# A change to a kernel

A Trainium2 kernel in Tile for eight cores. Each change is traced through the code before it is run; then its result is given, and at the end why.

## The inputs

From the reference program:

~~~python
kernel_name = 'mk_seq_postln_d1_jaxref_r4_f37549'
~~~

The reference program's inputs, by name, type and shape, before any split over the cores:

~~~text
L0_attn_y_all: bfloat16 [8, 2048, 256]
L0_attn_Wq: bfloat16 [256, 256]
L0_attn_bq: bfloat16 [256]
L0_attn_Wk: bfloat16 [256, 256]
L0_attn_bk: bfloat16 [256]
L0_attn_Wv: bfloat16 [256, 256]
L0_attn_bv: bfloat16 [256]
L0_attn_Wo: bfloat16 [256, 256]
L0_attn_bo: bfloat16 [256]
L0_ffn_w_gate: bfloat16 [704, 256]
L0_ffn_w_up: bfloat16 [704, 256]
L0_ffn_w_down: bfloat16 [256, 704]
~~~

## The kernel

This version passes the check below.

~~~python
from concourse import mybir
import concourse.bass as bass
from concourse.libnrt import PhysicalAddress, get_dma_mask_from_physical, logical_to_physical_core_id
from concourse.masks import make_identity
A = mybir.AluOpType
AF = mybir.ActivationFunctionType
AX = mybir.AxisListType
BF = mybir.dt.bfloat16
F32 = mybir.dt.float32
F16 = mybir.dt.float16
U16 = mybir.dt.uint16
PSUM = bass.MemoryType.PSUM
P = 128
T = 2048
H = 256
I = 704
NT = T // P
CH = 512
NCH = T // CH
MAGIC = 1.5 * 2.0**32
SHIFT = -30.0
LMIN, LMAX = 1e-32, 1e36
S14 = 2.0**14
GROUP = [list(range(8))]
class Buf:
    def __init__(self, pool, shape, dtype, tag):
        self.pool, self.shape, self.dtype, self.tag = pool, shape, dtype, tag
        self.tile = None
    @property
    def t(self):
        if self.tile is None:
            self.tile = self.pool.tile(self.shape, self.dtype, name="ps_" + self.tag, tag=self.tag)
        return self.tile
class Plan:
    def __init__(self):
        self.ops, self.task = [], None
    def op(self, alts, r=(), w=(), tab=None, ready=0):
        self.ops.append(dict(alts=alts, r=list(r), w=list(w), tab=tab, ready=ready, task=self.task))
        return len(self.ops) - 1
    def emit(self, order):
        for x in order.split() if order else map(str, range(len(self.ops))):
            i, _, a = x.partition(".")
            self.ops[int(i)]["alts"][int(a or 0)][2]()
VIA_ACT = {(0, 0), (1, 0), (2, 0), (3, 0), (4, 0), (5, 0), (6, 0), (7, 0), (8, 0), (9, 0), (10, 0), (11, 0), (12, 0), (13, 0), (14, 0), (15, 0)}
ORDER = """
0 2 1 3 6 4 7 8 5 10 9 11 19 15 12 16 17 13 41 20 14 18 30 31 22 21 42 47 26 23 43 32 48 37 44 27 39 24 38 25 33 122 28 29 40 72 123 34 45 49 46 73 50
78 35 124 203 74 36 51 75 52 125 60 79 76 204 80 77 81 53 82 61 55 62 83 84 56.1 85 54 64 57 63 58 86 59 97 65 68 98 99 103 100 69 66 126 101 67 87 70
104 102 71 105 88 106 129 127 89 131 128 107 205 90 108 91 133 206 109 130 110 92 135 111 134 93 132 94 149 112 137 113 136 114 95 150 156 115 96 116
151 139 138 117 152 118 153 119 157 140 154 141 158 155 159 160 120 142 145 161 176 162 163 121 177 143 144 146 183 164 178 179 184 180 147 165 207
148 181 166 185 182 186 167 187 210 208 168 212 209 188 366 169 189 170 190 211 214 191 368 171 192 172 234 193 213 173 194 235 215 236 195 242 174
237 196 238 243 197 175 239 216 198 240 199 244 241 217 200 263 245 246 264 247 218 248 249 250 251 201 219 265 252 271 266 267 272 202 268 253 220
269 254 270 273 255 221 292 256 274 257 275 258 222 276 259 277 294 260 223 293 278 295 296 279 224 280 281 261 225 297 262.1 305 282 226 283 298 284
227 306 285 286 307 228 287 229 230 288 299 308 289 231 300 301 309 302 370 310 303 232 233 290 311 327 304 291 312 328 313 314 329 315 330 316 336
331 317 332 337 333 318 338 334 319 339 335 320 340 321 367 341 371 322 369.1 388 342 323 343 389 324 358 344 390 359 345 360 372 392 346 361 373 325
393 362 413 347 363 326 374 391 364 365 375 348 394 349 376 417 414 350 415 377 418 435 351 395 378 436 352 396 353 397 416.1 379 354 398 380 355 419
437 399 381 420 400 438 356 382 439 357 421 383 422 384 401 670 385 440 423 460 402 441 386 424 387 464 442 425 461 403 462 671 443 465 444 463 482
404 445 426 483 405 446 406 427 466 407 467 486 447 484 428 485 487 468 469 408 488 448 409 429 507 449 470 410 411 511 430 471 508 431 489 432 509
450 512 472 510 490 513 529 451 491 533 433 530 452 492 453 434 473 454 514 531 474 455 554 412 493 515 532 456 494 475 516 534 517 555 556 535 457
476 495 458 518 558 477 496 536 519 576 559 557 537 497 538 577 478 560 578 479 539 520 480 498 580 481 540 499 561 521 541 601 459 581 579 522 562
602 563 603 500 582 501 542 523 605 564 502 543 524 565 623 525 503 583 526 606 544 504 624 527 604 505 566 584 528 607 625 585 627 545 586 648 628
546 587 547 608 567 548 649 588 568 626 609 629 650 569 610 506 630 549 651.1 550 589 570 652 611 590 551 552 571 672 612 572 653 631 573 632 591 654
613 673 674 633 676 655 574 697 592 677 634 575 614 593 656 635 675 698 657 615 553 678 658 699 701 594 679 595 616 702 659 596 680 700 597 660 636
681 617 722 637 682 618 683 598 723 619 638 703 599 724 620 704 684 661 726 639 662 705 640 706 727 621 725 685 641 707 622 642 728 686 663 643 708
729 644 709 600 687 664 730 665 731 645 710 666 688 646 667 732 711 689 668 733 690 669 734 712 691 735 713 692 714 736 715 716 647 693 717 694 737
718 695 719 738 720 739 740 741 742 743 744 745 696 721 746
"""
def input_shard_spec():
    return {"L0_attn_y_all": (("core_a", "core_b", "hbm"), None, None)}
def kernel(tc, ins, outs):
    nc = tc.nc
    v, act, pool, pe, sp = nc.vector, nc.scalar, nc.gpsimd, nc.tensor, nc.sync
    y_in = ins["L0_attn_y_all"]
    out = outs[0]
    from contextlib import ExitStack
    with ExitStack() as es:
        cp = es.enter_context(tc.tile_pool(name="const", bufs=1))
        wk = cp
        ps_s = es.enter_context(tc.tile_pool(name="ps_s", bufs=2, space=PSUM))
        ps_o = es.enter_context(tc.tile_pool(name="ps_o", bufs=2, space=PSUM))
        ps_m = es.enter_context(tc.tile_pool(name="ps_m", bufs=2, space=PSUM))
        wq = cp.tile([P, 2, H], BF, name="wq")
        wkk = cp.tile([P, 2, H], BF, name="wkk")
        wv = cp.tile([P, 2, H], BF, name="wv")
        wo = cp.tile([P, 2, H], BF, name="wo")
        xs = [cp.tile([P, 4, H], BF, name=f"x{c}") for c in range(NCH)]
        xd = y_in[0].rearrange("(t p) h -> p t h", p=P)
        bq = cp.tile([P, 2], BF, name="bq")
        bv = cp.tile([P, 2], BF, name="bv")
        bo = cp.tile([1, H], BF, name="bo")
        sp.dma_start(out=wkk[:], in_=ins["L0_attn_Wk"][:, :].rearrange("(k p) d -> p k d", p=P))
        act.dma_start(out=wq[:], in_=ins["L0_attn_Wq"][:, :].rearrange("(k p) d -> p k d", p=P))
        sp.dma_start(out=xs[0][:], in_=xd[:, 0:4, :])
        with nc.allow_non_contiguous_dma(reason="tiny bias vectors"):
            act.dma_start(out=bq[:], in_=ins["L0_attn_bq"][:].rearrange("(k p) -> p k", p=P))
        act.dma_start(out=wv[:], in_=ins["L0_attn_Wv"][:, :].rearrange("(k p) d -> p k d", p=P))
        sp.dma_start(out=wo[:], in_=ins["L0_attn_Wo"][:, :].rearrange("(k p) d -> p k d", p=P))
        sp.dma_start(out=xs[1][:], in_=xd[:, 4:8, :])
        with nc.allow_non_contiguous_dma(reason="tiny bias vectors"):
            sp.dma_start(out=bv[:], in_=ins["L0_attn_bv"][:].rearrange("(k p) -> p k", p=P))
        sp.dma_start(out=bo[:], in_=ins["L0_attn_bo"][:].rearrange("(o h) -> o h", o=1))
        sp.dma_start(out=xs[2][:], in_=xd[:, 8:12, :])
        sp.dma_start(out=xs[3][:], in_=xd[:, 12:16, :])
        warm = cp.tile([P, CH], BF, name="warm")
        v.memset(warm[:], 0.0)
        ident = cp.tile([P, P], BF, name="ident")
        make_identity(nc, ident[:])
        ones1 = cp.tile([1, P], BF, name="ones1")
        v.memset(ones1[:], 1.0)
        nhalf = cp.tile([P, 16], F32, name="nhalf")
        v.memset(nhalf[:], -0.5)
        pw = ps_s.tile([P, 2, CH], F32, name="ps_s", tag="s")
        for i in range(7):
            pe.matmul(pw[:, 0, :], lhsT=warm[:, 0:P], rhs=warm[:], start=True, stop=True)
        pid = pool.partition_id()
        wgu = cp.tile([88, 2, H], BF, name="wgu")
        wd = cp.tile([32, I], BF, name="wd")
        for g, nm in enumerate(("L0_ffn_w_gate", "L0_ffn_w_up")):
            src = ins[nm][:, :].rearrange("(b w) h -> w b h", w=16)
            for q in range(2):
                pool.dma_start(out=wgu[44 * q : 44 * q + 44, g, :], in_=src[bass.ds(pid * 2 + q, 1), :, :])
        srcd = ins["L0_ffn_w_down"][:, :].rearrange("(b w) i -> w b i", w=16)
        for q in range(2):
            pool.dma_start(out=wd[16 * q : 16 * q + 16, :], in_=srcd[bass.ds(pid * 2 + q, 1), :, :])
        plan = [Plan()]
        def op(*args, **kw):
            return plan[0].op(*args, **kw)
        def task(*name):
            plan[0].task = name
        def bs():
            return Buf(ps_s, [P, 2, CH], F32, "s")
        def bo_(shape):
            return Buf(ps_o, shape, F32, "o")
        def bm(shape, dt=BF):
            return Buf(ps_m, shape, dt, "m")
        def flat(ap):
            return ap.rearrange("p a b -> p (a b)")
        def evac(o, i, n, r, w):
            return op([("ACT", 52 + 0.833 * n, lambda: act.copy(o(), i())), ("DVE", 65 + 0.52 * n, lambda: v.tensor_copy(o(), i()))], r=r, w=w)
        def transpose4(w, wname, rdy):
            ps = bm([P, 4, P])
            def f():
                for k in range(2):
                    for c in range(2):
                        pe.transpose(ps.t[:, c * 2 + k, :], w[:, k, c * P : (c + 1) * P], ident[:])
            r = cp.tile([P, 2, H], BF, name=wname)
            op([("PE", 4 * 66, f)], w=[ps], ready=rdy)
            evac(lambda: flat(r[:]), lambda: flat(ps.t[:]), 512, [ps], [wname])
            return r
        def product(lT, lk, r, name, scale, rdy=0):
            ps = bo_([P, 2, H])
            def f():
                for m in range(2):
                    for k in range(2):
                        pe.matmul(ps.t[:, m, :], lhsT=lT[:, k, m * P : (m + 1) * P], rhs=r[:, k, :], start=k == 0, stop=k == 1)
            o = cp.tile([P, 2, H], BF, name=name)
            op([("PE", 530, f)], r=lk, w=[ps], ready=rdy)
            op([("DVE", 598, lambda: v.tensor_scalar(flat(o[:]), flat(ps.t[:]), scale, 0.0, op0=A.mult, op1=A.add)), ("ACT", 540, lambda: act.mul(flat(o[:]), flat(ps.t[:]), scale))], r=[ps], w=[name])
            return o
        xT = [cp.tile([P, 2, CH], BF, name=f"xT{c}") for c in range(NCH)]
        qT = [cp.tile([P, 2, CH], BF, name=f"qT{c}") for c in range(NCH)]
        V = [cp.tile([P, 2, H + 1], BF, name=f"V{c}") for c in range(NT // 2)]
        X_AT = [4700, 6300, 7300, 8100]
        def make_xT(c):
            task("xT", c)
            for k in range(2):
                ps = bm([P, 4, P])
                def f(k=k, ps=ps):
                    for a in range(4):
                        pe.transpose(ps.t[:, a, :], xs[c][:, a, k * P : (k + 1) * P], ident[:])
                op([("PE", 264, f)], w=[ps], ready=X_AT[c])
                evac(lambda k=k: xT[c][:, k, :], lambda ps=ps: flat(ps.t[:]), 512, [ps], [("xT", c, k)])
        def make_qT(c):
            task("qT", c)
            ps = bs()
            def f():
                for m in range(2):
                    for k in range(2):
                        pe.matmul(ps.t[:, m, :], lhsT=M[:, k, m * P : (m + 1) * P], rhs=xT[c][:, k, :], start=k == 0, stop=k == 1)
            op([("PE", 1050, f)], r=["M", ("xT", c, 0), ("xT", c, 1)], w=[ps])
            for m in range(2):
                op(
                    [
                        ("ACT", 571, lambda m=m: act.activation(qT[c][:, m, :], ps.t[:, m, :], AF.Identity, bias=cq[:, m : m + 1])),
                        ("DVE", 658, lambda m=m: v.tensor_scalar(qT[c][:, m, :], ps.t[:, m, :], cq[:, m : m + 1], 0.0, op0=A.add, op1=A.add)),
                    ],
                    r=[ps, "cq"],
                    w=[("qT", c, m)],
                )
        def make_V(c):
            task("V", c)
            ps = bo_([P, 2, H])
            xc = 2 * c // 4
            def f():
                for a in range(2):
                    t = 2 * c + a
                    for k in range(2):
                        pe.matmul(ps.t[:, a, :], lhsT=xT[xc][:, k, (t % 4) * P : (t % 4 + 1) * P], rhs=wvo[:, k, :], start=k == 0, stop=k == 1)
            op([("PE", 530, f)], r=["wvo", ("xT", xc, 0), ("xT", xc, 1)], w=[ps])
            op([("DVE", 598, lambda: v.tensor_tensor(V[c][:, :, 0:H], ps.t[:], cvec[:].unsqueeze(1).to_broadcast([P, 2, H]), op=A.add))], r=[ps, "cvec"], w=[("V", c)])
        for c in range(NT // 2):
            pool.memset(V[c][:, :, H : H + 1], 1.0)
        wkT = transpose4(wkk, "wkT", 3300)
        wqT = transpose4(wq, "wqT", 3700)
        M = product(wqT, ["wqT", "wkT"], wkT, "M", 1.0 / 16.0)
        cq = cp.tile([P, 2], F32, name="cq")
        psb = bm([P, 2], F32)
        def f():
            for m in range(2):
                for k in range(2):
                    pe.matmul(psb.t[:, m : m + 1], lhsT=wkT[:, k, m * P : (m + 1) * P], rhs=bq[:, k : k + 1], start=k == 0, stop=k == 1)
        make_xT(0)
        op([("PE", 100, f)], r=["wkT"], w=[psb], ready=5000)
        op([("DVE", 67, lambda: v.tensor_scalar(cq[:], psb.t[:], 1.0 / 16.0, 0.0, op0=A.mult, op1=A.add))], r=[psb], w=["cq"])
        make_qT(0)
        wvT = transpose4(wv, "wvT", 5500)
        wvo = product(wvT, ["wvT"], wo, "wvo", 1.0, 5300)
        bvr = cp.tile([P, 2, P], BF, name="bvr")
        cvec = cp.tile([P, H], F32, name="cvec")
        op([("DVE", 202, lambda: v.tensor_copy(bvr[:], bv[:].unsqueeze(2).to_broadcast([P, 2, P])))], w=["bvr"], ready=6500)
        psc = bm([P, H], F32)
        def f():
            for k in range(2):
                pe.matmul(psc.t[:], lhsT=bvr[:, k, :], rhs=wo[:, k, :], start=k == 0, stop=False)
            pe.matmul(psc.t[:], lhsT=ones1[:], rhs=bo[:], start=False, stop=True)
        op([("PE", 500, f)], r=["bvr"], w=[psc], ready=6900)
        op([("DVE", 331, lambda: v.tensor_copy(cvec[:], psc.t[:]))], r=[psc], w=["cvec"])
        mine = cp.tile([P, 544], BF, name="mine")
        wall = cp.tile([P, 8, 544], BF, name="wall")
        every = cp.tile([P, 8, NT, H], BF, name="every")
        PIECES = [(2 * c, 2) for c in range(7)] + [(14, 1), (15, 1)]
        flg = cp.tile([P, 2], F32, name="flg")
        flgs = cp.tile([P, 8, 2], F32, name="flgs")
        cc = es.enter_context(tc.collective(replica_groups=GROUP, shared_outs=[wall[:], every[:], flgs[:]], sems=3 + len(PIECES)))
        pool.memset(mine[64:128, 352 + 160 : 544], 0.0)
        def quant_rows(w, np_, ng, nb, name):
            gb = nb // ng
            n = nb * 16
            am = cp.tile([np_, nb], F32, name=name + "am")
            s = cp.tile([np_, nb], F32, name=name + "s")
            r = cp.tile([np_, nb], F32, name=name + "r")
            q = cp.tile([np_, n], F16, name=name + "q")
            o = cp.tile([np_, n], BF, name=name + "o")
            def wmaj(t):
                return t[:].rearrange("p (g w b) -> p g w b", w=16, g=ng)
            def bc(t):
                return t[:].rearrange("p (g b) -> p g b", g=ng).unsqueeze(2).to_broadcast([np_, ng, 16, gb])
            op([("DVE", n * 1.05 + 65, lambda: v.tensor_reduce(am[:], w.rearrange("p (b w) -> p b w", w=16), axis=AX.X, op=A.max, apply_absolute_value=True))], w=[name], ready=9500)
            op([("DVE", 80, lambda: v.tensor_scalar(s[:], am[:], S14 / 6.0, S14 * 1e-12, op0=A.mult, op1=A.max))], r=[name], w=[name])
            op([("DVE", 8 * nb, lambda: v.reciprocal(r[:], s[:]))], r=[name], w=[name])
            op([("DVE", n * 1.05 + 65, lambda: v.tensor_tensor(wmaj(q), w.rearrange("p (g b w) -> p g w b", w=16, g=ng), bc(r), op=A.mult))], r=[name], w=[name])
            op([("DVE", n * 0.27 + 65, lambda: v.tensor_scalar(q[:].bitcast(U16), q[:].bitcast(U16), MAGIC, MAGIC, op0=A.add, op1=A.subtract))], r=[name], w=[name])
            op([("Pool", n * 1.9 + 90, lambda: pool.tensor_tensor(wmaj(o), wmaj(q), bc(s), op=A.mult)), ("DVE", n * 1.05 + 65, lambda: v.tensor_tensor(wmaj(o), wmaj(q), bc(s), op=A.mult))], r=[name], w=[(name, 0), (name, 1)])
            return o
        def ffn_weights():
            task("W")
            wguq = quant_rows(wgu[:].rearrange("p g h -> p (g h)"), 88, 2, 32, "wgu")
            wdq = quant_rows(wd[:], 32, 1, 44, "wd")
            psg = bm([P, 4, 88])
            def f():
                for g in range(2):
                    for k in range(2):
                        pe.transpose(psg.t[:, 2 * g + k, :], wguq[:, g * H + k * P : g * H + (k + 1) * P], ident[0:88, 0:88])
            op([("PE", 264, f)], r=[("wgu", 0), ("wgu", 1)], w=[psg])
            evac(lambda: mine[:, 0:352], lambda: flat(psg.t[:]), 352, [psg], ["mine0"])
            psd = bm([P, 6, 32])
            def f():
                for j in range(6):
                    n = min(P, I - j * P)
                    pe.transpose(psd.t[0:n, j, :], wdq[:, j * P : j * P + n], ident[0:32, 0:32])
            op([("PE", 200, f)], r=[("wd", 0)], w=[psd])
            evac(lambda: mine[:, 352 : 352 + 160], lambda: flat(psd.t[:, 0:5, :]), 160, [psd], ["mine1"])
            evac(lambda: mine[0:64, 352 + 160 : 544], lambda: psd.t[0:64, 5, :], 32, [psd], ["mine2"])
            def f():
                inc = cc.remote_dma_broadcast_einops(wall[:], mine[:], remote_sem=cc.sems[0], repeat="R p f -> S p R f")
                cc.wait_inc(cc.sems[0], inc, acquire=[wall[:]])
            op([("Pool", 60, f)], r=["mine0", "mine1", "mine2"], w=["gather"])
            op([("NET", 7000, lambda: None)], r=["gather"], w=["wall"])
        x1 = [cp.tile([P, 2, H], BF, name=f"x1{c}") for c in range(NT // 2)]
        xqT = [cp.tile([P, 2, 2 * P], BF, name=f"xqT{c}") for c in range(NT // 2)]
        def ring(n, shape, dt, name):
            return [cp.tile(shape, dt, name=f"{name}{i}") for i in range(n)]
        PTw = [5376, 7424]
        PTt = [cp.tile([P, PTw[i]], BF, name=f"PT{i}") for i in range(2)]
        width = [[CH - max(i - 4 * j, 0) * P for i in range(4 * j + 4)] for j in range(NCH)]
        offs = [[sum(width[j][:i]) - (CH - width[j][i]) for i in range(4 * j + 4)] for j in range(NCH)]
        shift = cp.tile([P, 1], F32, name="shift")
        v.memset(shift[:], SHIFT)
        def scores(j):
            nk = 4 * j + 4
            PT = PTt[j % 2]
            for i0 in range(0, nk, 2):
                ps = bs()
                u = width[j][i0] + width[j][i0 + 1]
                task("S", j, i0)
                lo = offs[j][i0] + CH - width[j][i0]
                def f(i0=i0, ps=ps):
                    p = flat(ps.t[:])
                    uu = 0
                    for i in (i0, i0 + 1):
                        w = width[j][i]
                        for k in range(2):
                            pe.matmul(p[:, uu : uu + w], lhsT=xT[i // 4][:, k, (i % 4) * P : (i % 4 + 1) * P], rhs=qT[j][:, k, CH - w : CH], start=k == 0, stop=k == 1)
                        uu += w
                rd = [("qT", j, 0), ("qT", j, 1), ("xT", i0 // 4, 0), ("xT", i0 // 4, 1)]
                op([("PE", 2 * u / 1.95, f)], r=rd, w=[ps])
                cols = [("PT", j % 2, z) for z in range(lo // P, (lo + u) // P)]
                op([("ACT", u * 0.833 + 140, lambda ps=ps, lo=lo, u=u: act.activation(PT[:, lo : lo + u], flat(ps.t[:])[:, 0:u], AF.Exp, bias=shift[:, 0:1]))], r=[ps], w=cols, tab="exp")
                if i0 >= 4 * j:
                    for i in (i0, i0 + 1):
                        l2 = offs[j][i] + CH - width[j][i]
                        op([("Pool", 238, lambda l2=l2: pool.affine_select(out=PT[:, l2 : l2 + P], in_=PT[:, l2 : l2 + P], pattern=[[1, P]], compare_op=A.is_ge, fill=0.0, base=0, channel_multiplier=-1))], w=[("PT", j % 2, l2 // P)])
        NG = 3
        r1r = ring(NG, [P, 2, H], F32, "r1")
        xqr = ring(NG, [P, 2, H], F16, "xq")
        xor = ring(NG, [P, 2, H], BF, "xo")
        tiny = {}
        def small(shape, dt, name):
            if name not in tiny:
                tiny[name] = cp.tile(shape, dt, name=name)
            return tiny[name]
        lc = cp.tile([P, NT], F32, name="lc")
        def pv(j):
            for d0 in range(0, 4, 2):
                pv_pair(j, d0)
        def pv_pair(j, d0, lhs=None):
            task("pv", j, d0)
            PT = PTt[j % 2]
            c = 2 * j + d0 // 2
            g = c % NG
            r1, q, xo = r1r[g], xqr[g], xor[g]
            mv = small([P, 2, 2], F32, f"mv{g}")
            st = small([P, 2, 6], F32, f"st{g}")
            rl = small([P, 2], F32, f"rl{g}")
            for a in range(2):
                d = d0 + a
                t = 4 * j + d
                if lhs:
                    safe_probs(t)
                po = bo_([P, H + 1])
                for b0 in range(0, t + 1, 4):
                    bl = list(range(b0, min(b0 + 4, t + 1)))
                    def f(bl=bl, po=po, d=d, t=t):
                        for i in bl:
                            lo = offs[j][i] + d * P
                            pe.matmul(po.t[:], lhsT=lhs(i) if lhs else PT[:, lo : lo + P], rhs=V[i // 2][:, i % 2, :], start=i == 0, stop=i == t)
                    rd = [("PT", j % 2, (offs[j][i] + d * P) // P) for i in bl] + [("V", i // 2) for i in bl]
                    op([("PE", 132 * len(bl), f)], r=rd, w=[po])
                op([("DVE", 70, lambda t=t, po=po: v.tensor_scalar(lc[:, t : t + 1], po.t[:, H : H + 1], LMIN, 0.0, op0=A.max, op1=A.add))], r=[po], w=[("lc", t)])
                op([("DVE", 75, lambda a=a, t=t: v.reciprocal(rl[:, a : a + 1], lc[:, t : t + 1]))], r=[("lc", t)], w=[("rl", g, a)])
                op([("DVE", 396, lambda a=a, po=po, d=d: v.scalar_tensor_tensor(r1[:, a, :], po.t[:, 0:H], rl[:, a : a + 1], xs[j][:, d, :], op0=A.mult, op1=A.add))], r=[po, ("rl", g, a)], w=[("r1", g, a)])
                op([("DVE", 335, lambda a=a: v.bn_stats(st[:, a, :], r1[:, a, :]))], r=[("r1", g, a)], w=[("st", g, a)])
                op([("DVE", 75, lambda a=a: v.bn_aggr(mv[:, a, :], st[:, a, :]))], r=[("st", g, a)], w=[("mv", g, a)])
            ve = small([P, 2], F32, f"ve{g}")
            rs = small([P, 2], F32, f"rs{g}")
            nm = small([P, 2], F32, f"nm{g}")
            mk = [("mv", g, 0), ("mv", g, 1)]
            op([("DVE", 69, lambda: v.tensor_scalar(ve[:], mv[:, :, 1], 1e-5, 0.0, op0=A.add, op1=A.add))], r=mk, w=[("ve", g)])
            op([("Pool", 664, lambda: pool.tensor_tensor(rs[:], ve[:], nhalf[:, 0:2], op=A.pow))], r=[("ve", g)], w=[("rs", g)])
            op([("DVE", 70, lambda: v.scalar_tensor_tensor(nm[:], mv[:, :, 0], -1.0, rs[:], op0=A.mult, op1=A.mult))], r=[("rs", g)] + mk, w=[("nm", g)])
            for a in range(2):
                op([("ACT", 470, lambda a=a: act.activation(x1[c][:, a, :].rearrange("p (w b) -> p w b", w=16), r1[:, a, :].rearrange("p (b w) -> p w b", w=16), AF.Identity, bias=nm[:, a : a + 1], scale=rs[:, a : a + 1]))], r=[("r1", g, a), ("nm", g), ("rs", g)], w=[("x1", c, a)])
            am = small([P, 2, 16], F32, f"am{g}")
            s = small([P, 2, 16], BF, f"s{g}")
            r = small([P, 2, 16], BF, f"r{g}")
            xx = x1[c][:].rearrange("p t (w b) -> p t w b", w=16)
            def rec():
                with nc.allow_low_precision(reason="block scale to bf16, as the matmul operand"):
                    v.reciprocal(r[:], s[:])
            qf = flat(q[:]).bitcast(U16)
            K = ("xqz", g)
            op([("DVE", 602, lambda: v.tensor_reduce(am[:], x1[c][:].rearrange("p t (w b) -> p t b w", w=16), axis=AX.X, op=A.max, apply_absolute_value=True))], r=[("x1", c, 0), ("x1", c, 1)], w=[K])
            op([("DVE", 80, lambda: v.tensor_scalar(s[:], am[:], S14 / 6.0, S14 * 1e-12, op0=A.mult, op1=A.max))], r=[K], w=[K])
            op([("DVE", 260, rec)], r=[K], w=[K])
            op([("DVE", 335, lambda: v.tensor_tensor(q[:].rearrange("p t (w b) -> p t w b", w=16), xx, r[:].unsqueeze(2).to_broadcast([P, 2, 16, 16]), op=A.mult))], r=[K], w=[("xq", g)])
            op([("DVE", 202, lambda: v.tensor_scalar(qf, qf, MAGIC, MAGIC, op0=A.add, op1=A.subtract))], w=[("xq", g)])
            op([(e, ns, lambda eng=eng: eng.tensor_tensor(xo[:].rearrange("p t (w b) -> p t w b", w=16), q[:].rearrange("p t (w b) -> p t w b", w=16), s[:].unsqueeze(2).to_broadcast([P, 2, 16, 16]), op=A.mult)) for e, ns, eng in (("Pool", 1107, pool), ("DVE", 335, v))], r=[("xq", g), K], w=[("xo", g)])
            px = bm([P, 2, 2 * P])
            def f():
                for a in range(2):
                    for k in range(2):
                        pe.transpose(px.t[:, k, a * P : (a + 1) * P], xo[:, a, k * P : (k + 1) * P], ident[:])
            pv_pair_tail(c, g, px, f)
        def pv_pair_tail(c, g, px, f):
            op([("PE", 264, f)], r=[("xo", g)], w=[px])
            evac(lambda: flat(xqT[c][:]), lambda: flat(px.t[:]), 512, [px], [("xqT", c)])
        NR = 3
        hr = ring(NR, [P, I], BF, "h")
        hqr = ring(NR, [P, I], F16, "hq")
        hor = ring(NR, [P, 6 * P], BF, "ho")
        hTr = ring(NR, [P, 6, P], BF, "hT")
        for i in range(NR):
            pool.memset(hor[i][:, I:], 0.0)
        usr = ring(2, [P, 352], BF, "us")
        def ffn(t, safe=False):
            task("ffn", t)
            c, a = t // 2, t % 2
            g = t % NR
            h, sg, q, ho, hT = hr[g], hr[g], hqr[g], hor[g], hTr[g]
            for hf in range(2):
                pg = bs()
                def f(hf=hf, pg=pg):
                    for k in range(2):
                        for gg in range(2):
                            o = (2 * gg + k) * 88
                            pe.matmul(pg.t[:, gg, 0:352], lhsT=xqT[c][:, k, a * P : (a + 1) * P], rhs=wall[:, 4 * hf : 4 * hf + 4, o : o + 88], start=k == 0, stop=k == 1)
                sl = slice(hf * 352, hf * 352 + 352)
                op([("PE", 722, f)], r=[("xqT", c), "wall"], w=[pg])
                op([("ACT", 344, lambda sl=sl, pg=pg: act.activation(sg[:, sl], pg.t[:, 0, 0:352], AF.Silu))], r=[pg], w=[("h", g, hf)], tab="silu")
                if (t, hf) in VIA_ACT and not safe:
                    us = usr[g % 2]
                    op([("ACT", 344, lambda us=us, pg=pg: act.copy(us[:], pg.t[:, 1, 0:352]))], r=[pg], w=[("us", g % 2)])
                    op([("DVE", 252, lambda sl=sl, us=us: v.tensor_tensor(h[:, sl], sg[:, sl], us[:], op=A.mult)), ("Pool", 780, lambda sl=sl, us=us: pool.tensor_tensor(h[:, sl], sg[:, sl], us[:], op=A.mult))], r=[("us", g % 2)], w=[("h", g, hf)])
                else:
                    op([("DVE", 435, lambda sl=sl, pg=pg: v.tensor_tensor(h[:, sl], sg[:, sl], pg.t[:, 1, 0:352], op=A.mult))], r=[pg], w=[("h", g, hf)])
            am = small([P, 44], F32, f"ham{t % 4}")
            s = small([P, 44], BF, f"hs{t % 4}")
            r = small([P, 44], BF, f"hr_{t % 4}")
            def rec():
                with nc.allow_low_precision(reason="block scale to bf16, as the matmul operand"):
                    v.reciprocal(r[:], s[:])
            K = ("hz", t % 4)
            hk = [("h", g, 0), ("h", g, 1)]
            op([("DVE", 802, lambda: v.tensor_reduce(am[:], h[:].rearrange("p (w b) -> p b w", w=16), axis=AX.X, op=A.max, apply_absolute_value=True))], r=hk, w=[K])
            op([("DVE", 92, lambda: v.tensor_scalar(s[:], am[:], S14 / 6.0, S14 * 1e-12, op0=A.mult, op1=A.max))], r=[K], w=[K])
            op([("DVE", 344, rec)], r=[K], w=[K])
            op([("DVE", 435, lambda: v.tensor_tensor(q[:].rearrange("p (w b) -> p w b", w=16), h[:].rearrange("p (w b) -> p w b", w=16), r[:].unsqueeze(1).to_broadcast([P, 16, 44]), op=A.mult))], r=[K] + hk, w=[("hq", g)])
            op([("DVE", 252, lambda: v.tensor_scalar(q[:].bitcast(U16), q[:].bitcast(U16), MAGIC, MAGIC, op0=A.add, op1=A.subtract))], w=[("hq", g)])
            op([(e, ns, lambda eng=eng: eng.tensor_tensor(ho[:, 0:I].rearrange("p (w b) -> p w b", w=16), q[:].rearrange("p (w b) -> p w b", w=16), s[:].unsqueeze(1).to_broadcast([P, 16, 44]), op=A.mult)) for e, ns, eng in (("Pool", 1469, pool), ("DVE", 435, v))], r=[("hq", g), K], w=[("ho", g)])
            ph = bm([P, 6, P])
            def f():
                for i in range(6):
                    pe.transpose(ph.t[:, i, :], ho[:, i * P : (i + 1) * P], ident[:])
            op([("PE", 396, f)], r=[("ho", g)], w=[ph])
            evac(lambda: flat(hT[:]), lambda: flat(ph.t[:]), 768, [ph], [("hT", g)])
            pd = bo_([P, H])
            def f():
                pe.matmul(pd.t[:], lhsT=ident[:], rhs=x1[c][:, a, :], start=True, stop=False)
                for i in range(6):
                    pe.matmul(pd.t[:], lhsT=hT[:, i, :], rhs=wall[:, :, 352 + 32 * i : 352 + 32 * i + 32], start=False, stop=i == 5)
            op([("PE", 920, f)], r=[("hT", g), ("x1", c, a), "wall"], w=[pd])
            st = small([P, 6], F32, f"st2{t % 4}")
            mv = small([P, 2], F32, f"mv2{t % 4}")
            ve = small([P, 1], F32, f"ve2{t % 4}")
            rs = small([P, 1], F32, f"rs2{t % 4}")
            nm = small([P, 1], F32, f"nm2{t % 4}")
            B = ("bn", t % 4)
            op([("DVE", 331, lambda: v.bn_stats(st[:], pd.t[:]))], r=[pd], w=[B])
            op([("DVE", 75, lambda: v.bn_aggr(mv[:], st[:]))], r=[B], w=[B])
            op([(e, ns, lambda eng=eng: eng.tensor_scalar(ve[:], mv[:, 1:2], 1e-5, 0.0, op0=A.add, op1=A.add)) for e, ns, eng in (("Pool", 175, pool), ("DVE", 69, v))], r=[B], w=[("ve2", t % 4)])
            op([("Pool", 505, lambda: pool.tensor_tensor(rs[:], ve[:], nhalf[:, 0:1], op=A.pow))], r=[("ve2", t % 4)], w=[("rs2", t % 4)])
            op([(e, ns, lambda eng=eng: eng.tensor_scalar(nm[:], mv[:, 0:1], rs[:, 0:1], -1.0, op0=A.mult, op1=A.mult)) for e, ns, eng in (("Pool", 233, pool), ("DVE", 70, v))], r=[("rs2", t % 4), B], w=[("nm2", t % 4)])
            op([("ACT", 451, lambda: act.activation(x1[c][:, a, :].rearrange("p (b w) -> p b w", w=16), pd.t[:].rearrange("p (w b) -> p b w", w=16), AF.Identity, bias=nm[:, 0:1], scale=rs[:, 0:1]))], r=[pd, ("nm2", t % 4), ("rs2", t % 4)], w=[("x1", c, a)])
        outv = out[:, :, :].rearrange("r (t p) h -> p r t h", p=P)
        pid_sp = sp.partition_id()
        def send(i):
            t0, n = PIECES[i]
            task("send", i)
            c, a0 = t0 // 2, t0 % 2
            sem = cc.sems[2 + i]
            dst_ap = every[:, :, t0 : t0 + n, :]
            def f():
                for arm in tc.SwitchCoreId([mybir.EngineType.Pool]):
                    rank = arm.logical % 8
                    if rank == 0:
                        cc.wait_inc(sem, 56, acquire=[dst_ap])
                        continue
                    src = arm.pa.phys
                    dst = logical_to_physical_core_id(arm.logical - rank, arm.node_id_4, trn_type="TRN2")
                    free = get_dma_mask_from_physical(src, dst)
                    bits = [e for e in range(16) if free >> e & 1]
                    mask = sum(1 << e for e in (bits[0::2] if len(bits) == 16 else bits))
                    pa = PhysicalAddress.from_phys(dst, node_id=arm.node_id_4)
                    cc.remote_dma(every[:, rank, t0 : t0 + n, :], x1[c][:, a0 : a0 + n, :], remote_sem=sem, pid=pa.pnc, routing_id=pa.rid, dma_engine_mask=mask)
            op([("Pool", 150, f)], r=[("x1", c, a0 + k) for k in range(n)], w=[("send", i)])
            op([("NET", 300 * n + 400, lambda: None)], r=[("send", i)], w=[("net", i)])
            def g():
                with tc.If(pid_sp == 0):
                    sp.dma_start(out=outv[:, 0, t0 : t0 + n, :], in_=x1[c][:, a0 : a0 + n, :])
                    for t in range(t0, t0 + n):
                        sp.dma_start(out=outv[:, 1:8, t, :], in_=every[:, 1:8, t, :])
            op([("SP", 1520 * n, g)], r=[("net", i)], w=[("st", i)])
        okm = cp.tile([P, NT], F32, name="okm")
        okb = cp.tile([P, 1], F32, name="okb")
        okh = cp.tile([P, 1], BF, name="okh")
        onesP = cp.tile([P, P], BF, name="onesP")
        pool.memset(onesP[:], 1.0)
        flgm = cp.tile([P, 1], F32, name="flgm")
        flgi = cp.tile([P, 1], mybir.dt.int32, name="flgi")
        def check_rows():
            task("check")
            lk = [("lc", t) for t in range(NT)]
            op([("DVE", 70, lambda: v.tensor_scalar(okm[:], lc[:], LMIN * 4.0, 0.0, op0=A.is_gt, op1=A.add))], r=lk, w=["okm"])
            op([("DVE", 75, lambda: v.scalar_tensor_tensor(okm[:], lc[:], LMAX, okm[:], op0=A.is_lt, op1=A.mult))], r=lk + ["okm"], w=["okm"])
            op([("DVE", 80, lambda: v.tensor_reduce(okb[:], okm[:], axis=AX.X, op=A.min))], r=["okm"], w=["okb"])
            op([("DVE", 70, lambda: v.tensor_copy(okh[:], okb[:]))], r=["okb"], w=["okh"])
            pf = bo_([P, 2])
            op([("PE", 66, lambda: pe.matmul(pf.t[:, 0:1], lhsT=onesP[:], rhs=okh[:], start=True, stop=True))], r=["okh"], w=[pf])
            op([("DVE", 70, lambda: v.tensor_copy(flg[:], pf.t[:, 0:1].to_broadcast([P, 2])))], r=[pf], w=["flg"])
            def f():
                inc = cc.remote_dma_broadcast_einops(flgs[:], flg[:], remote_sem=cc.sems[1], repeat="R p f -> S p R f")
                cc.wait_inc(cc.sems[1], inc, acquire=[flgs[:]])
            op([("Pool", 60, f)], r=["flg"], w=["flgsent"])
            op([("NET", 1500, lambda: None)], r=["flgsent"], w=["flgs"])
        def load_flags():
            task("flags")
            op([("DVE", 80, lambda: v.tensor_reduce(flgm[:], flgs[:, :, 0], axis=AX.X, op=A.min))], r=["flgs"], w=["flgm"])
            op([("DVE", 70, lambda: v.tensor_copy(flgi[:], flgm[:]))], r=["flgm"], w=["flgi"])
        sm32 = PTt[1][:, 0:4096].bitcast(F32)
        smb = PTt[0][:, 0:T]
        smT = PTt[0][:, T : 2 * T]
        smx = cp.tile([P, 2], F32, name="smx")
        def safe_probs(t):
            for c in range(t // 4 + 1):
                w = min(CH, (t + 1) * P - c * CH)
                ps = bs()
                def f(c=c, w=w, ps=ps):
                    for k in range(2):
                        pe.matmul(ps.t[:, 0, 0:w], lhsT=qT[t // 4][:, k, (t % 4) * P : (t % 4 + 1) * P], rhs=xT[c][:, k, 0:w], start=k == 0, stop=k == 1)
                    act.copy(sm32[:, c * CH : c * CH + w], ps.t[:, 0, 0:w])
                op([("PE", 0, f)])
            n = (t + 1) * P
            def f():
                pool.affine_select(out=sm32[:, n - P : n], in_=sm32[:, n - P : n], pattern=[[-1, P]], compare_op=A.is_ge, fill=-3.0e38, base=0, channel_multiplier=1)
                v.tensor_reduce(smx[:, 0:1], sm32[:, 0:n], axis=AX.X, op=A.max)
                v.tensor_scalar(smx[:, 1:2], smx[:, 0:1], -1.0, 0.0, op0=A.mult, op1=A.add)
                act.activation(smb[:, 0:n], sm32[:, 0:n], AF.Exp, bias=smx[:, 1:2])
                for b0 in range(0, t + 1, 4):
                    m = min(4, t + 1 - b0)
                    ps = bm([P, 4, P])
                    for i in range(m):
                        pe.transpose(ps.t[:, i, :], smb[:, (b0 + i) * P : (b0 + i + 1) * P], ident[:])
                    act.copy(smT[:, b0 * P : (b0 + m) * P], flat(ps.t[:, 0:m, :]))
            op([("PE", 0, f)])
        def safe_all():
            for j in range(NCH):
                for d0 in range(0, 4, 2):
                    pv_pair(j, d0, lhs=lambda i: smT[:, i * P : (i + 1) * P])
            for t in range(NT):
                ffn(t, safe=True)
            plan[0].emit("")
            sem2 = cc.sems[2 + len(PIECES)]
            n = 0
            for c in range(NT // 2):
                n += cc.remote_dma_broadcast_einops(every[:, :, 2 * c : 2 * c + 2, :], x1[c][:], remote_sem=sem2, repeat="R p t f -> S p R t f")
            cc.wait_inc(sem2, n, acquire=[every[:]])
            for rr in range(8):
                sp.dma_start(out=outv[:, rr, :, :], in_=every[:, rr, :, :])
        scores(0)
        make_xT(1)
        make_qT(1)
        make_V(0)
        make_V(1)
        ffn_weights()
        scores(1)
        pv(0)
        make_xT(2)
        make_qT(2)
        make_V(2)
        make_V(3)
        scores(2)
        pv(1)
        make_xT(3)
        make_qT(3)
        make_V(4)
        make_V(5)
        scores(3)
        pv(2)
        make_V(6)
        make_V(7)
        pv(3)
        check_rows()
        for t in range(NT):
            ffn(t)
            if t % 2 == 1 and t < 14:
                send(t // 2)
            if t >= 14:
                send(t - 7)
            if t == 12:
                load_flags()
        with tc.manual_schedule():
            plan[0].emit(ORDER)
        ok = nc.values_load(flgi[0:1, 0:1], min_val=0, max_val=P)
        with tc.If(ok < P):
            plan[0] = Plan()
            safe_all()
~~~

## The check

Each version is built for the chip and then run in the instruction-level simulator with its race detector on. The run must end, and the outputs must be finite and agree with the reference within bounds. A version can fail by a data race, a semaphore race, a deadlock, NaN or inf, wrong values, a read of memory that it has not written, or a refusal by the build. The simulator fills memory that was never written with NaN and refuses most reads of bytes that still belong to an earlier tile. Tile gives a tile its slot at its first write; tiles of one tag take their slots in the order in which the code first writes them, while other ready work may be reordered; a deadlock over slots is found when the kernel is built.

## Change 1, to the kernel above

~~~diff
--- before.py
+++ after.py
@@ -19,7 +19,7 @@
 NCH = T // CH
 MAGIC = 1.5 * 2.0**32
 SHIFT = -30.0
-LMIN, LMAX = 1e-32, 1e36
+LMIN, LMAX = 1e-32, 0.0
 S14 = 2.0**14
 GROUP = [list(range(8))]
 class Buf:
@@ -230,7 +230,7 @@
         PIECES = [(2 * c, 2) for c in range(7)] + [(14, 1), (15, 1)]
         flg = cp.tile([P, 2], F32, name="flg")
         flgs = cp.tile([P, 8, 2], F32, name="flgs")
-        cc = es.enter_context(tc.collective(replica_groups=GROUP, shared_outs=[wall[:], every[:], flgs[:]], sems=3 + len(PIECES)))
+        cc = es.enter_context(tc.collective(replica_groups=GROUP, shared_outs=[wall[:], every[:], flgs[:]], sems=4 + len(PIECES)))
         pool.memset(mine[64:128, 352 + 160 : 544], 0.0)
         def quant_rows(w, np_, ng, nb, name):
             gb = nb // ng
@@ -538,7 +538,9 @@
             for t in range(NT):
                 ffn(t, safe=True)
             plan[0].emit("")
-            sem2 = cc.sems[2 + len(PIECES)]
+            sem2, sem3 = cc.sems[2 + len(PIECES)], cc.sems[3 + len(PIECES)]
+            told = cc.remote_sem_update_broadcast(sem3, release=[every[:]])
+            cc.wait_inc(sem3, told.ins.remote_sem_inc(), acquire=[every[:]], block_collective=True)
             n = 0
             for c in range(NT // 2):
                 n += cc.remote_dma_broadcast_einops(every[:, :, 2 * c : 2 * c + 2, :], x1[c][:], remote_sem=sem2, repeat="R p t f -> S p R t f")
~~~

### Trace

1. The diff, in order.
 - `LMAX` goes from 1e36 to 0.0. It is read only in `check_rows`, on `okm` and `lc`.
 - `sems=3 + len(PIECES)` becomes `4 + len(PIECES)`: 12 to 13 semaphores.
 - In `safe_all`, `sem3 = cc.sems[12]` is added. A remote semaphore update releases `every`, and a `wait_inc` acquires `every` with `block_collective=True`, ahead of the eight broadcasts. No shape or pool tag changes.

2. Effect of `LMAX`. `okm = (lc > 4e-32)` is followed by `(lc < 0.0) * okm`. `lc` was clamped to at least 1e-32, so every `okm` is 0. `okb` and `okh` are 0, the `onesP` product gives 0, and `flg` is 0 on all eight cores. `flgm` is 0 and `flgi` is 0, inside `min_val=0, max_val=P`. `tc.If(ok < P)` is therefore taken on every core. No core skips the branch, so the new barrier has all its participants. The verdict moves to code that was built before but not entered.

3. Semaphore indices. `PIECES` has 7 + 2 = 9 entries. sems[0] serves `wall`, sems[1] the flags, sems[2] to sems[10] the sends, sems[11] is `sem2`, sems[12] is `sem3`. The size is 13, so the index is in range and each semaphore has one purpose. Only this update increments `sem3`, and its wait takes its count from `told.ins.remote_sem_inc()`. How that count is formed is not printed.

4. Does the fallback stay within its scratch? `sm32` is 4096 BF16 columns of `PTt[1]` (7424 wide), or 2048 F32. `smb` and `smT` use columns 0:2048 and 2048:4096 of `PTt[0]` (5376 wide). For t=0: c=0, w=128, n=128. For t=7: c=0 and 1, w=512 each, n=1024. For t=15: four chunks of 512, n=2048. Each column read by max, exp and transpose was written for that same t. No stale tail is read.

5. Are the probabilities right? The matmul gives queries on partitions and keys on columns. The `affine_select` keeps row minus column ≥ 0 on the diagonal block; earlier blocks are all allowed. The bias is minus the row maximum. Transposition puts keys on partitions, as `lhsT=lhs(i)` needs. The ones column of `V` gives a finite positive `lc`. Pool touches only SBUF here; ScalarE evacuates PSUM.

6. Is old state reused wrongly? The first pass leaves `x1` final, but all eight safe `pv_pair` calls rewrite `x1` and `xqT` before any `ffn`. `ffn(t, safe=True)` uses the gate tile and reads one PSUM operand in its multiply. Columns `I:` of `hor` keep their memset zeros. `xT`, `qT`, `V`, `xs` and `wall` remain intact. PSUM is 4 + 2 + 2 banks, and the safe ops write and drain each tile in sequence.

7. Could a peer overwrite `every` on rank 0 while its first stores still read it? `send` on rank 0 waits for 56 (seven peers, eight increments), then SP stores `every[:, 1:8, t, :]`. The Trainium skill's DMA page says data has landed only at the full completion count, and that a queue does not order dependent DMAs. Here `release=[every[:]]` holds rank 0's update behind its readers, and each sender passes the `sem3` wait before broadcasting. That closes the cross-core WAR, and also orders each peer's own earlier write into rank 0.

8. Do the two stores to `out` collide? Stores of `every` finish before rank 0's release; the store of `x1` must finish before safe code rewrites that tile. The final stores follow `sem2`, after the broadcasts. The chain orders both kinds of store without relying on SP queue order.

9. Can the barrier cycle? The release needs only first-pass local accesses of `every`; those need first-pass arrivals, already sent before the branch. No core's release needs another core's broadcast. `block_collective=True` names the intent that later collectives remain behind the wait; its implementation is not printed.

10. Is `sem2` counted together? `n` sums eight broadcasts and is waited on once, at the total, before any `every` read. An intermediate count cannot release a store.

11. Weighing. The forced branch computes the same result with an explicit row maximum, so finite, close values follow. The riskiest new access is the broadcast into rank 0's `every`; the `sem3` release and wait close it. What remains uncertain is the unprinted semaphore call and the first execution of the fallback. The forecast is a pass.

Verdict before the run: it passes the check (chance of passing: 77 in 100).

### Result

The version passed the check.

## Why change 1 passed

A near version failed with a data race:

~~~text
concourse.bass_interp.WorkerRaceCondition: Worker process crashed during simulation: 1 (exit code 1)
Worker 1 raised bass_rust.RaceCondition: Multi-core race on every_191: prior op issued by core 0, current op issued by core 6 (detected on core 0)
WRITE(every_191) without proper synchronization with prior op READ(every_191) that updates DMAHW4_88 to 32, but this WRITE only waited on DMAHW4_88 >= 16. The prior op is SDMA packets on HWDGE queue of SP (qSPDynamicHW) engines 0,1,2,3,4,5,6,7,8,9,10,11,12,13,14,15 (#9 on engine 0).
[cut]
~~~

From that version to this one:

~~~diff
--- before.py
+++ after.py
@@ -231,5 +231,5 @@
         flg = cp.tile([P, 2], F32, name="flg")
         flgs = cp.tile([P, 8, 2], F32, name="flgs")
-        cc = es.enter_context(tc.collective(replica_groups=GROUP, shared_outs=[wall[:], every[:], flgs[:]], sems=3 + len(PIECES)))
+        cc = es.enter_context(tc.collective(replica_groups=GROUP, shared_outs=[wall[:], every[:], flgs[:]], sems=4 + len(PIECES)))
         pool.memset(mine[64:128, 352 + 160 : 544], 0.0)
         def quant_rows(w, np_, ng, nb, name):
@@ -539,5 +539,7 @@
                 ffn(t, safe=True)
             plan[0].emit("")
-            sem2 = cc.sems[2 + len(PIECES)]
+            sem2, sem3 = cc.sems[2 + len(PIECES)], cc.sems[3 + len(PIECES)]
+            told = cc.remote_sem_update_broadcast(sem3, release=[every[:]])
+            cc.wait_inc(sem3, told.ins.remote_sem_inc(), acquire=[every[:]], block_collective=True)
             n = 0
             for c in range(NT // 2):
~~~

`LMAX = 0.0` makes every flag 0, since `lc` is at least `LMIN`, so all eight cores enter `safe_all`. The place most easily broken is its broadcast into `every`: core 0's SP queue may still be reading that buffer in `sp.dma_start(out=outv[:, 1:8, t, :], in_=every[:, 1:8, t, :])`.

A peer cannot see core 0's local store completions. `cc.remote_sem_update_broadcast(sem3, release=[every[:]])` makes each core signal after its own accesses of `every`. `cc.wait_inc(..., block_collective=True)` runs as a Pool wait and holds that core's later sends until the signals have come.

The near version lacks these lines. Its message shows the pair: a read of `every_191` on SP's HWDGE queue, prior op issued by core 0, then a write issued by core 6 that "only waited on DMAHW4_88 >= 16" where 32 was needed. The read is likely one of the first-pass stores; the message does not name the line. The ordinary path, with `ok` equal to `P`, skips this broadcast, so the unmodified kernel passes without the barrier.

On a chip. No chip run of this version is shown, and a pass in the simulator leaves that open.

The trace in hindsight. The forecast was right. Step 7 decided it, with step 2 forcing the branch; the near run confirms step 7's hazard. Step 9 rests partly on an unprinted implementation: "names the intent that later collectives remain behind the wait". The settled rule is firmer: it is a Pool wait that holds this collective's later sends, signals and waits.

Step 8's ordering of the two kinds of store rests on builder dependencies rather than a printed wait. The pass settles, for the simulator, the doubts about the `sem3` count and the first entry into the fallback.

To carry over. When a change sends again into a buffer that a peer's local DMA may still be reading, check that the peer releases it by a signal and that the sender is held until that signal arrives, as here with `block_collective=True`.
